# A change to a kernel

A Trainium2 kernel in raw Bass. Each change is traced through the code before it is run; then its result is given, and at the end why.

## The inputs

From the reference program:

~~~python
kernel_name = 'mk_sandwich_d2_jaxref_r4_1eff1b'
~~~

The reference program's inputs, by name, type and shape:

~~~text
L0_attn_x: float32 [8, 1024, 256]
L0_attn_Wq1: float32 [256, 256]
L0_attn_Wq2: float32 [256, 256]
L0_attn_Wk1: float32 [256, 256]
L0_attn_Wk2: float32 [256, 256]
L0_attn_Wv: float32 [256, 512]
L0_attn_Wo: float32 [512, 256]
L0_attn_lq1: float32 [16, 16]
L0_attn_lk1: float32 [16, 16]
L0_attn_lq2: float32 [16, 16]
L0_attn_lk2: float32 [16, 16]
L0_ffn_W1: float32 [1024, 256]
L0_ffn_b1: float32 [1024]
L0_ffn_W2: float32 [256, 1024]
L0_ffn_b2: float32 [256]
L1_attn_W1: float32 [256, 512]
L1_attn_b1: float32 [512]
L1_attn_W2: float32 [256, 256]
L1_attn_b2: float32 [256]
L1_attn_conv_shared_weight: float32 [16, 15]
L1_ffn_gate_w: float32 [16, 256]
L1_ffn_gate_b: float32 [16]
L1_ffn_We1: float32 [16, 256, 128]
L1_ffn_be1: float32 [16, 128]
L1_ffn_We2: float32 [16, 128, 256]
L1_ffn_be2: float32 [16, 256]
L1_ffn_We3: float32 [16, 256, 128]
L1_ffn_be3: float32 [16, 128]
L1_ffn_ws1: float32 [256, 256]
L1_ffn_bs1: float32 [256]
L1_ffn_ws2: float32 [256, 256]
L1_ffn_bs2: float32 [256]
L1_ffn_ws3: float32 [256, 256]
L1_ffn_bs3: float32 [256]
~~~

## The kernel

This version passes the check below. Parts that the changes do not touch are left out, as marked.

~~~python
import math
from contextlib import ExitStack
import concourse.bass as bass
from concourse import mybir
F32, BF16 = mybir.dt.float32, mybir.dt.bfloat16
ALU, ACT, AX = mybir.AluOpType, mybir.ActivationFunctionType, mybir.AxisListType
P = 128
B, S, E = 8, 1024, 256
H, D = 16, 16
VD = 2 * D
VC = VD
VO = VD + 1
EC = E // P
GT = 4
GN = GT * P
G = B * S // GN
GB = S // GN
SB = S // P
# ... lines 19 to 28 left out
MASKED = -1e30
BIG = 1e30
class Chain:
    def __init__(self, eng, sem, per_turn=0):
        self.eng, self.sem, self.per, self.base, self.n = eng, sem, per_turn, 0, 0
    def turn(self, g):
        assert self.n in (0, self.per), (self.n, self.per)
        self.base, self.n = g * self.per, 0
# ... lines 37 to 39 left out
    def wait(self):
        self.eng.wait_ge(self.sem, self.base + self.n)
# ... lines 42 to 60 left out
def wait_apart(eng, go, sem, value):
    if isinstance(value, int):
        eng.wait_ge(sem, value)
        return
    with eng.register() as count:
        eng.reg_mov(count, value)
        eng.wait_ge(go, 1)
        eng.wait_ge(sem, count)
class Mem:
    def __init__(self, nc, ctx, tag):
        self.nc, self.ctx, self.tag = nc, ctx, tag
    def sb(self, name, shape, dt=F32):
        return self.ctx.enter_context(self.nc.sbuf_tensor(f"{self.tag}_{name}", shape, dt))
    def ps(self, name, shape=(P, 512)):
        return self.ctx.enter_context(self.nc.psum_tensor(f"{self.tag}_{name}", list(shape), F32))
    def sem(self, name):
        return self.nc.semaphore(f"{self.tag}_{name}").__enter__()
    def sems(self, name, n):
        return [self.sem(f"{name}{i}") for i in range(n)]
def mean_var(v, chain, go, src, stats, mv, tiles):
    for t in range(tiles):
        chain.mark(v.bn_stats(stats[:, t, :], src(t)))
    wait_apart(v, go, chain.sem, chain.base + chain.n)
    for t in range(tiles):
        chain.mark(v.bn_aggr(mv[:, t, :], stats[:, t, :]))
    chain.wait()
def bcast(ap, shape):
    return ap.to_broadcast(shape)
def prepare(nc, I, C):
    with ExitStack() as ctx:
        t = Mem(nc, ctx, "pre")
        wload, small = t.sem("wload"), t.sem("small")
        zeroed, poolc, vec, acts, tot = (t.sem(n) for n in ("zeroed", "poolc", "vec", "acts", "tot"))
        ones = t.sb("ones", [P, P])
        part = t.sb("part", [P, 2])
        thr = C["thr"]
        lqk = t.sb("lqk", [P, 4, H * D])
        lsum = t.sb("lsum", [P, 2, H])
        fmax = t.sb("fmax", [P, EC])
        wmean = t.sb("wmean", [P, EC * H])
        centre = t.sem("centre")
        fsum = t.sb("fsum", [P, EC])
        psum = t.ps("tot")
        block = ctx.enter_context(nc.Block())
        @block.sync
        def _(sp):
            sp.dma_start(C["wqk"][:], I["wqk"].rearrange("m (c p) n -> p m c n", p=P)).then_inc(C["s_qkv"], 16)
            sp.dma_start(C["wv"][:], I["Wv"].rearrange("(c p) n -> p c n", p=P)).then_inc(C["s_qkv"], 16)
            sp.dma_start(C["w1t"][:], I["w1t"].rearrange("(c p) n -> p c n", p=P)).then_inc(wload, 16)
            sp.dma_start(C["w2t"][:], I["w2t"].rearrange("(c p) n -> p c n", p=P)).then_inc(wload, 16)
            for h in range(H):
                r = h * D % P
                sp.dma_start(C["filt"][r:r + D, h * D // P, :],
                             I["cw"][h, :].partition_broadcast(D)).then_inc(small, 16)
            for n, name in enumerate(("lq1", "lk1", "lq2", "lk2")):
                sp.dma_start(lqk[:, n, :], I[name].rearrange("h d -> (h d)").partition_broadcast(P)).then_inc(small, 16)
            sp.dma_start(C["fold"][:], I["fold"]).then_inc(small, 16)
        @block.gpsimd
# ... lines 119 to 139 stand in the diff
            nc.tensor.matmul(psum[:, 0:2], ones[:], part[:], start=True, stop=True).then_inc(tot, 1)
        @block.scalar
        def _(act):
            act.wait_ge(vec, 9)
            nc.scalar.activation(lsum[:], lsum[:], ACT.Exp).then_inc(acts, 1)
            for c in range(EC):
                nc.scalar.activation(C["filt"][:, c, :], C["filt"][:, c, :], ACT.Exp).then_inc(acts, 1)
        @block.vector
        def _(v):
            ch = Chain(v, vec)
            v.sem_inc(C["go"], 1)
            ch.mark(v.memset(ones[:], 1.0))
            v.wait_ge(C["s_qkv"], 32)
            wv = C["wv"][:].rearrange("p c (h v) -> p (c h) v", h=H)
            v.tensor_reduce(wmean[:], wv, AX.X, ALU.add).then_inc(centre, 1)
            v.wait_ge(centre, 1)
            v.tensor_scalar(wmean[:], wmean[:], 1.0 / VD, None, ALU.mult).then_inc(centre, 1)
            v.wait_ge(centre, 2)
            v.tensor_tensor(wv, wv, bcast(wmean[:].unsqueeze(2), [P, EC * H, VD]), ALU.subtract).then_inc(centre, 1)
            v.wait_ge(wload, 32)
            w = [C["w1t"][:].rearrange("p c n -> p (c n)"), C["w2t"][:].rearrange("p c n -> p (c n)")]
            for n in range(2):
                ch.mark(v.tensor_reduce(part[:, n:n + 1], w[n], AX.X, ALU.add, apply_absolute_value=True))
            assert ch.n == 3
            v.wait_ge(small, 16 * (H + 5))
            for n in range(2):
                ch.link(v.tensor_tensor(lqk[:, 2 * n, :], lqk[:, 2 * n, :], lqk[:, 2 * n + 1, :], ALU.mult))
                ch.mark(v.tensor_reduce(lsum[:, n, :], lqk[:, 2 * n, :].rearrange("p (h d) -> p h d", h=H), AX.X, ALU.add))
            ch.link(v.tensor_reduce(fmax[:], C["filt"][:], AX.X, ALU.max))
            assert ch.n == 8
            v.tensor_tensor(C["filt"][:], C["filt"][:], bcast(fmax[:].unsqueeze(2), [P, EC, K]), ALU.subtract).then_inc(vec, 1)
            ch.n += 1
            v.wait_ge(acts, 1 + EC)
            ch.link(v.tensor_tensor(lsum[:, 0, :], lsum[:, 1, :], lsum[:, 0, :], ALU.subtract))
            for b in range(B):
                ch.mark(v.tensor_scalar(C["neglam"][:, b * H:(b + 1) * H], lsum[:, 0, :], -LAM_INIT, None, ALU.add))
            ch.link(v.tensor_reduce(fsum[:], C["filt"][:], AX.X, ALU.add))
            ch.link(v.reciprocal(fsum[:], fsum[:]))
            ch.link(v.tensor_tensor(C["filt"][:], C["filt"][:], bcast(fsum[:].unsqueeze(2), [P, EC, K]), ALU.mult))
            v.wait_ge(tot, 1)
            ch.link(v.tensor_scalar(thr[:, :, 0], psum[:, 0:2], 1.0 / (FF * E), 1e-8, ALU.mult, ALU.max))
            ch.link(v.tensor_scalar(thr[:, :, 1], thr[:, :, 0], -0.5, None, ALU.mult))
            ch.link(v.tensor_scalar(thr[:, :, 0], thr[:, :, 0], 0.5, None, ALU.mult))
def later_weights(I, C):
    w = []
    for name, we, ws in (("xw1", "We1", "ws1"), ("xw3", "We3", "ws3")):
        for c in range(EC):
            w.append((C[name][:, c, 0:NE], I[we].rearrange("e (c p) n -> c p e n", p=P)[c], C["s_moe"]))
            w.append((C[name][:, c, NE:NX], I[ws].rearrange("(c p) (x n) -> c p x n", p=P, x=NSH)[c], C["s_moe"]))
    w += [(C["xw2"][:, 0:NE], I["We2"].rearrange("e p n -> p e n"), C["s_moe"]),
          (C["xw2"][:, NE:NX], I["ws2"].rearrange("(x p) n -> p x n", p=P), C["s_moe"]),
          (C["xb1"][:], I["xb1"], C["s_moe"]), (C["xb3"][:], I["xb3"], C["s_moe"]), (C["xb2"][:], I["be2"], C["s_moe"]),
          (C["bs2"][:], I["bs2"].partition_broadcast(P), C["s_moe"]),
          (C["gw"][:], I["gw"].rearrange("(c p) e -> p c e", p=P), C["s_moe"])]
    w += [(C["gb"][:, t], I["gb"].partition_broadcast(P), C["s_moe"]) for t in range(GT)]
    C["n_moe"] = 16 * len(w)
    w += [(C["wo"][:], I["Wo"].rearrange("(c p) n -> p c n", p=P), C["s_ffn"]), (C["b1"][:], I["b1"], C["s_ffn"]),
# ... lines 197 to 201 left out
def project(nc, I, C, x_in, parts, values):
    with ExitStack() as ctx:
# ... lines 204 to 255 left out
        def _(v):
# ... lines 257 to 259 left out
            def pre(g, r, uses):
                st.turn(g)
                v.wait_ge(x_loaded[r], 16 * uses)
                mean_var(v, st, C["go"], lambda t: x[:, r, t], stats, mv, GT)
                v.tensor_scalar(var[:], mv[:, :, 1], EPS, None, ALU.add).then_inc(var_ready, 1)
# ... lines 265 to 300 left out
                for t in range(GT):
                    act.wait_ge(v_ready, g * GT + t + 1)
                    act.activation(vs[:, r, :, t, 0:VC - 1], vp[t % 2][:].rearrange("p (h v) -> p h v", h=H)[:, :, 0:VC - 1],
                                   ACT.Copy).then_inc(v_copied, 1)
            xt_copy(0, 0)
            turns(act, G, 2, body)
        @block.tensor
        def _(pe):
            pe.wait_ge(C["s_qkv"], 32)
            def transposes(g):
                pe.wait_ge(xn_ready, g + 1)
                for c in range(EC):
                    for t in range(GT):
                        ins = nc.tensor.transpose(tp[c][:, t * P:(t + 1) * P], xn[:, t, c * P:(c + 1) * P], C["ident"][:])
                    ins.then_inc(tp_ready, 1)
            def body(g, i, r, left):
                pe.wait_ge(xt_ready, (g + 1) * EC)
                for n in range(NQ):
                    pe.wait_ge(qk_split, g * NQ + n + 1)
                    for c in range(EC):
                        ins = nc.tensor.matmul(qk[n % 4][:], C["wqk"][:, n // EC, c, n % EC * P:(n % EC + 1) * P],
                                               xt[:, r, c], start=(c == 0), stop=(c == EC - 1))
                    ins.then_inc(qk_ready, 1)
                if left:
                    transposes(g + 1)
                for t in range(GT):
                    pe.wait_ge(v_copied, g * GT + t + 1)
                    for c in range(EC):
                        ins = nc.tensor.matmul(vp[t % 2][:], xt[:, r, c, t * P:(t + 1) * P], C["wv"][:, c],
                                               start=(c == 0), stop=(c == EC - 1))
                    ins.then_inc(v_ready, 1)
            transposes(0)
            turns(pe, G, 2, body)
def attend(nc, I, C, parts, values, heads):
    PAIRS = [(0, 0), (0, 1), (1, 0), (1, 1), (0, 2), (2, 0)]
    KR = len(PAIRS) * D
    SL = 4
    T = B * H
    HB = GN // P
    SCALE = 1.0 / math.sqrt(D)
    OW = 2 * VO
    ST = [(half, j, mp, max(0, j - HB * half) * P) for half in (1, 0) for j in range(HB * (half + 1)) for mp in range(2)]
    NST = len(ST)
    at_st = {(half, j): n for n, (half, j, mp, off) in enumerate(ST) if mp}
    NSEL = 2 * 2 * HB
    ITEMS = [(mp, i) for mp in range(2) for k in range(HB) for i in (HB + k, k)]
    NI = len(ITEMS)
    ITEM_AT = [0, 1, 3, 4, 6, 8, 9, 10, 11, 12, 13, 15, 17, 18, 20, 23]
    LAG = 5
    PV1_AT = {min(at_st[1, j] + LAG - 1, NST - 1): j for j in range(1, SB, 2)}
    PV0_AT = {1 + j: j for j in range(1, HB, 2)}
    ROWS_AT = 1
    END1_AT = 3
    END0_AT = 12
    with ExitStack() as ctx:
        m = Mem(nc, ctx, "att")
# ... lines 357 to 363 stand in the diff
        rl = m.sb("rl", [P, HB, 2])
        o12 = m.sb("o12", [P, 2, HB, VD])
        ofin = m.sb("ofin", [P, 2, SB, VD])
        smax = [m.ps("smax_s"), m.ps("smax_b", (P, 1024))]
        tp = m.ps("tp")
        stp = [m.ps(f"st{i}") for i in range(2)]
        op = [m.ps(f"pv{i}") for i in range(2)]
        loaded, max_placed, o_stored = m.sems("loaded", SL), m.sems("max_placed", SL), m.sems("o_stored", 2)
        pv_done, o_copied = m.sems("pv_done", 2), m.sems("o_copied", 2)
        (ones_set, sm_ready, sm_reduced, mt_ready, mp_steps, mt_read, mp_ready, st_ready, exp_done, masked,
         ot_ready, ot_read, norm_steps, head_ready, rows_set) = (m.sem(n) for n in (
             "ones_set", "sm_ready", "sm_reduced", "mt_ready", "mp_steps", "mt_read", "mp_ready", "st_ready", "exp_done",
             "masked", "ot_ready", "ot_read", "norm_steps", "head_ready", "rows_set"))
        pd = parts.rearrange("k m (t d) n -> t k m d n", d=D)
        LOADS = 16 * (2 * len(PAIRS) + 1)
        PLACED = 16 * 3
        block = ctx.enter_context(nc.Block())
        @block.sync
        def _(sp):
            def load(t, s):
                for n, (a, b) in enumerate(PAIRS):
                    for side, part in ((0, a), (2, b)):
                        one = pd[t:t + 1, part, side:side + 2] if isinstance(t, int) else pd[bass.ds(t, 1), part, side:side + 2]
                        sp.dma_start(ops[n * D:(n + 1) * D, s, side:side + 2, :],
                                     one.rearrange("a m d n -> (a d) m n")).then_inc(loaded[s], 16)
                sp.dma_start(va[:, s].rearrange("p t v -> p (t v)"), at(values, t)).then_inc(loaded[s], 16)
            def place(t, s):
                sp.wait_ge(mp_ready, t + 1)
                for k in range(3):
                    sp.dma_start(ops[KR + k:KR + k + 1, s, 0:2, :], mpart[:, k, :]).then_inc(max_placed[s], 16)
            def store(t, q):
                sp.wait_ge(head_ready, 2 * (t + 1))
                sp.dma_start(at(heads, t), ofin[:, q].rearrange("p b v -> p (b v)")).then_inc(o_stored[q], 16)
            def body(t, i, r, left):
                if left >= 1:
                    place(t + 1, (r + 1) % SL)
                if left >= 3:
                    wait_pos(sp, pv_done[0], t)
                    load(t + 3, (r + 3) % SL)
                if not isinstance(t, int) or t:
                    store(t - 1, (r - 1) % 2)
                if isinstance(t, int) and t < SL:
                    for dst, src, sem in later[t::SL]:
                        sp.dma_start(dst, src).then_inc(sem, 16)
            later = later_weights(I, C)
            for t in range(3):
                load(t, t)
            sp.wait_ge(ones_set, 1)
            place(0, 0)
            turns(sp, T, SL, body)
            store(T - 1, (T - 1) % 2)
            for r in range(2):
                sp.wait_ge(o_stored[r], 16 * (T // 2))
        @block.tensor
        def _(pe):
            def max_item(t, s, n):
                mp, i = ITEMS[n]
                wait_pos(pe, sm_reduced, t * NI + n - 1)
# ... lines 422 to 431 stand in the diff
            def scores(t, s, n):
                half, j, mp, off = ST[n]
                wait_pos(pe, exp_done, t * NST + n - 1)
                nc.tensor.matmul(stp[n % 2][:, off:GN], ops[:, s, 2 + mp, j * P:(j + 1) * P],
                                 ops[:, s, mp, half * GN + off:(half + 1) * GN], start=True, stop=True).then_inc(st_ready, 1)
            def pv(t, s, half, j):
                last = HB * (half + 1) - 1
                if j == 1:
                    wait_pos(pe, o_copied[half], t)
                pe.wait_ge(exp_done, t * NST + at_st[half, j] + 1)
                if j >= HB * half:
                    pe.wait_ge(masked, t * NSEL + (1 - half) * 2 * HB + 2 * (j - HB * half + 1))
                for odd in range(2):
                    k = j - 1 + odd
                    off = max(0, k - HB * half) * P if k > 1 else 0
                    for mp in range(2):
                        row = (2 * odd + mp) * VC
                        ins = nc.tensor.matmul(op[half][row:row + VC, off:GN], va[:, s, k, :], pr[half][:, mp, k, off:GN],
                                               start=(j == 1), stop=(j == last), tile_position=(0, row))
                if j == last:
                    ins.then_inc(pv_done[half], 1)
            def end(t, half, mt):
                pe.wait_ge(o_copied[half], t + 1)
                wait_pos(pe, ot_read, 2 * t + (1 - half))
                if mt:
                    pe.wait_ge(mt_read, t + 3)
                for b in range(HB):
                    ins = nc.tensor.matmul(tp[:, b * OW:(b + 1) * OW], ot[half][:, b * P:(b + 1) * P], C["fold"][:],
                                           start=True, stop=True)
                ins.then_inc(ot_ready, 1)
            def body(t, i, r, left):
                s, s1, s2 = r, (r - 1) % SL, (r + 2) % SL
                first = isinstance(t, int) and t == 0
                pe.wait_ge(max_placed[s], PLACED * (i + 1))
                if left >= 2:
                    pe.wait_ge(loaded[s2], LOADS * (i + 1 + (r >= 2)))
                for n in range(NST):
                    scores(t, s, n)
                    if n == ROWS_AT and left >= 1:
                        wait_pos(pe, ot_read, 2 * (t - 1))
                        max_rows(t + 1)
                    if not first and n == END1_AT:
                        end(t - 1, 1, left >= 1)
                    if not first and n in PV0_AT:
                        pv(t - 1, s1, 0, PV0_AT[n])
                    if not first and n == END0_AT:
                        end(t - 1, 0, False)
                    if n in PV1_AT:
                        pv(t, s, 1, PV1_AT[n])
                    if left >= 2:
                        for k in range(NI):
                            if ITEM_AT[k] == n:
                                max_item(t + 2, s2, k)
            pe.wait_ge(rows_set, 1)
            pe.wait_ge(loaded[0], LOADS)
            for n in range(NI):
                max_item(0, 0, n)
            max_rows(0)
            pe.wait_ge(loaded[1], LOADS)
            pe.wait_ge(mt_read, 1)
            for n in range(NI):
                max_item(1, 1, n)
            turns(pe, T, SL, body)
            end(T - 1, 1, False)
            for j in range(1, HB, 2):
                pv(T - 1, (T - 1) % SL, 0, j)
            end(T - 1, 0, False)
        @block.scalar
        def _(act):
            def copy_o(t, half):
                act.wait_ge(pv_done[half], t + 1)
                wait_pos(act, ot_ready, 2 * t - half)
                act.activation(ot[half][:], op[half][:], ACT.Copy).then_inc(o_copied[half], 1)
            def body(t, i, r, left):
                for n, (half, j, mp, off) in enumerate(ST):
                    if j == 0 and mp == 0:
                        wait_pos(act, pv_done[half], t)
                    act.wait_ge(st_ready, t * NST + n + 1)
                    act.activation(pr[half][:, mp, j, off:GN], stp[n % 2][:, off:GN], ACT.Exp, scale=SCALE).then_inc(exp_done, 1)
                    if n == COPY0_AT and not (isinstance(t, int) and t == 0):
                        copy_o(t - 1, 0)
                copy_o(t, 1)
            COPY0_AT = 9
            turns(act, T, SL, body)
            copy_o(T - 1, 0)
        @block.gpsimd
        def _(pool):
            pool.memset(ops[KR:KR + 3, :, :, :].rearrange("p s m n -> p (s m n)"), 1.0).then_inc(ones_set, 1)
            def body(t, i, r, left):
                for n, (half, j, mp, off) in enumerate(ST):
                    if j >= HB * half:
                        wait_apart(pool, ones_set, exp_done, t * NST + n + 1)
                        d = pr[half][:, mp, j, off:off + P]
                        pool.affine_select(out=d, in_=d, compare_op=ALU.is_ge, fill=0.0, base=0,
                                           pattern=[[1, P]], channel_multiplier=-1).then_inc(masked, 1)
            turns(pool, T, SL, body)
        @block.vector
        def _(v):
            v.memset(pr[0][:, :, 1, 0:P], 0.0).then_inc(rows_set, 1)
            mc = Chain(v, mp_steps, 3)
# ... lines 532 to 540 stand in the diff
                v.tensor_scalar(mneg[:, 0], tp[0:2 * SB, 0:P], -1.0, None, ALU.mult).then_inc(mt_read, 1)
                v.wait_ge(mt_read, t + 1)
                if not isinstance(uses, int) or uses:
                    v.wait_ge(max_placed[s], PLACED * uses)
                mc.link(v.tensor_copy(mpart[:, 0], mneg[:, 0]))
                mc.link(v.tensor_tensor(mneg[:, 1], mneg[:, 0], mpart[:, 0], ALU.subtract))
                mc.link(v.tensor_copy(mpart[:, 1], mneg[:, 1]))
                v.tensor_tensor(mpart[:, 2], mneg[:, 1], mpart[:, 1], ALU.subtract).then_inc(mp_ready, 1)
            def norm(t, q, uses, half):
                k = 2 * t + (1 - half)
                nch.turn(k)
                v.wait_ge(ot_ready, k + 1)
                o = tp[:, 0:HB * OW].rearrange("p (b w) -> p b w", b=HB)
                nch.link(v.reciprocal(rl[:], o[:, :, VD:OW:VO]))
                lam = C["neglam"][:, t:t + 1] if isinstance(t, int) else C["neglam"][:, bass.ds(t, 1)]
                nch.mark(v.tensor_tensor(o12[:, 0], o[:, :, 0:VD], bcast(rl[:, :, 0:1], [P, HB, VD]), ALU.mult))
                nch.link(v.tensor_scalar(rl[:, :, 1], rl[:, :, 1], lam, None, ALU.mult))
                v.tensor_tensor(o12[:, 1], o[:, :, VO:VO + VD], bcast(rl[:, :, 1:2], [P, HB, VD]), ALU.mult).then_inc(ot_read, 1)
                v.wait_ge(ot_read, k + 1)
                wait_pos(v, o_stored[q], 16 * uses)
                v.tensor_tensor(ofin[:, q, half * HB:(half + 1) * HB], o12[:, 0], o12[:, 1], ALU.add).then_inc(head_ready, 1)
            def body(t, i, r, left):
                if left >= 1:
                    max_parts(t + 1, r, i + 1)
                for n in range(NI):
                    if left >= 2:
                        reduce_item(t + 2, n)
                    if n in NORM_AT and not (isinstance(t, int) and t == 0):
                        norm(t - 1, (r - 1) % 2, 2 * i + (r - 1) // 2, NORM_AT[n])
            NORM_AT = {3: 1, 10: 0}
            for n in range(NI):
                reduce_item(0, n)
            max_parts(0, 0, 0)
            for n in range(NI):
                reduce_item(1, n)
            turns(v, T, SL, body)
            for half in (1, 0):
                norm(T - 1, (T - 1) % 2, (T - 1) // 2, half)
class Power:
    def __init__(self, m, C):
        self.asked, self.told, self.C = m.sem("var_ready"), m.sem("rstd_ready"), C
    def request(self, ins):
        ins.then_inc(self.asked, 1)
    def receive(self, v, k):
        v.wait_ge(self.told, k + 1)
    def ask(self, v, ins, k):
        self.request(ins)
        self.receive(v, k)
    def serve(self, nc, pool, var, rstd, k):
        pool.wait_ge(self.asked, k + 1)
        nc.gpsimd.tensor_tensor(rstd, var, self.C["neghalf"][:, 0:var.shape[1]], ALU.pow).then_inc(self.told, 1)
def merge_and_ffn(nc, I, C, heads, x_in, x_out):
    HC = H * VD // P
    with ExitStack() as ctx:
        m = Mem(nc, ctx, "ffn")
        os_ = m.sb("os", [P, 2, H, GT, VD])
# ... lines 597 to 650 left out
        def _(pe):
            pe.wait_ge(C["s_ffn"], 48)
            def merge(g, base):
                pe.wait_ge(on_ready, g + 1)
                for c in range(HC):
                    wait_pos(pe, tp_copied, base + c - 1)
                    for t in range(GT):
                        ins = nc.tensor.transpose(tp[c % 2][:, t * P:(t + 1) * P], on[:, t, c * P:(c + 1) * P], C["ident"][:])
                    ins.then_inc(tp_ready, 1)
                for t in range(GT):
                    pe.wait_ge(tp_copied, base + HC)
# ... lines 662 to 667 left out
            def turn_x(g, base):
                pe.wait_ge(xn_ready, g + 1)
                for c in range(EC):
                    pe.wait_ge(tp_copied, base + HC + c - 1)
                    for t in range(GT):
                        ins = nc.tensor.transpose(tp[c % 2][:, t * P:(t + 1) * P], xn[:, t, c * P:(c + 1) * P], C["ident"][:])
# ... lines 674 to 699 left out
        def _(act):
# ... lines 701 to 704 left out
            def merged(base):
                for c in range(HC):
                    act.wait_ge(tp_ready, base + c + 1)
                    act.activation(mt[:, c], tp[c % 2][:], ACT.Copy).then_inc(tp_copied, 1)
            def x_group(base):
                for c in range(EC):
                    act.wait_ge(tp_ready, base + HC + c + 1)
# ... lines 712 to 728 left out
        def _(v):
# ... lines 730 to 733 left out
            def head_centre(g, r, uses):
# ... lines 735 to 738 left out
                hch.link(v.tensor_reduce(hm[:], src, AX.X, ALU.add))
# ... lines 740 to 742 left out
                hch.link(v.tensor_reduce(hv[:], sq[:], AX.X, ALU.add))
            def head_var():
                power.request(v.tensor_scalar(hv[:], hv[:], 1.0 / VD, EPS, ALU.mult, ALU.add))
# ... lines 746 to 754 left out
            def merged(g, r, uses, k):
# ... lines 756 to 759 left out
                mean_var(v, ach, C["go"], y, stats, mv, GT)
                power.ask(v, v.tensor_scalar(var[:], mv[:, :, 1], EPS, None, ALU.add), k)
# ... lines 762 to 769 left out
                v.tensor_tensor(x1[:, r], xs[:, r], yn[:], ALU.add).then_inc(x1_ready, 1)
                v.wait_ge(x1_ready, g + 1)
                mean_var(v, bch, C["go"], lambda t: x1[:, r, t], stats, mv, GT)
                power.ask(v, v.tensor_scalar(var[:], mv[:, :, 1], EPS, None, ALU.add), k + 1)
# ... lines 774 to 776 left out
            def finish_stats(g):
                cch.turn(g)
                wait_pos(v, out_ready, g)
                for n in range(2):
                    v.wait_ge(yo_ready, g * GT + 2 * n + 2)
                    v.tensor_tensor(yb[:, 2 * n:2 * n + 2], yo[n][:].rearrange("p (t e) -> p t e", t=2),
                                    bcast(C["b2"][:].unsqueeze(1), [P, 2, E]), ALU.add).then_inc(yo_read, 1)
                v.wait_ge(yo_read, 2 * g + 2)
                mean_var(v, cch, C["go"], lambda t: yb[:, t], stats, mv, GT)
                power.request(v.tensor_scalar(var[:], mv[:, :, 1], EPS, None, ALU.add))
            def finish(g, i, r, k):
# ... lines 788 to 792 left out
                v.tensor_tensor(xo[:, r], x1[:, r], yb[:], ALU.add).then_inc(out_ready, 1)
# ... lines 794 to 804 left out
            def ternary(n):
                w = C[("w1t", "w2t")[n]][:].rearrange("p c n -> p (c n)")
                tern.link(v.tensor_scalar(neg, w, C["thr"][:, n, 1:2], None, ALU.is_lt))
                tern.link(v.tensor_scalar(wt, w, C["thr"][:, n, 0:1], None, ALU.is_gt))
                tern.link(v.tensor_tensor(wt, wt, neg, ALU.subtract))
                tern.link(v.tensor_tensor(wt, wt, w, ALU.subtract))
                tern.link(v.tensor_tensor(w, w, wt, ALU.add))
# ... lines 812 to 823 left out
def convolve(nc, I, C, x_in, x_out):
# ... lines 825 to 830 left out
    with ExitStack() as ctx:
        m = Mem(nc, ctx, "cnv")
        xs, xn = m.sb("xs", [P, 2, SB, E]), m.sb("xn", [P, SB, E])
        xt = m.sb("xt", [P, EC, S])
        sg = m.sb("sg", [P, EC, S])
        gp = m.sb("gp", [P, 2, EC, S + 2 * PAD])
        acc = m.sb("acc", [P, EC, S])
        dg = m.sb("dg", [P, EC, NT, P])
        xo = m.sb("xo", [P, 2, SB, E])
        stats, mv, var, rstd = m.sb("stats", [P, SB, 6]), m.sb("mv", [P, SB, 2]), m.sb("var", [P, SB]), m.sb("rstd", [P, SB])
# ... lines 841 to 849 left out
        xg = x_in.rearrange("(b t p) e -> b p t e", p=P, t=SB)
        og = x_out.rearrange("(b t p) e -> b p t e", p=P, t=SB)
# ... lines 852 to 873 left out
        def _(pe):
            pe.wait_ge(C["s_conv"], 64)
            pe.wait_ge(edges, 2 + EC * NT)
            def gates(b):
# ... lines 878 to 880 left out
                for n, (c, h) in enumerate(TILES):
                    wait_pos(pe, tp_copied, b * NTL + n - 1)
                    for t in range(GT):
                        ins = nc.tensor.transpose(tp[n % 2][:, t * P:(t + 1) * P], xn[:, h * GT + t, c * P:(c + 1) * P], C["ident"][:])
# ... lines 885 to 901 left out
            def body(b, i, r, left):
# ... lines 903 to 905 left out
                for t in range(SB):
                    if t % 2 == 0:
                        wait_pos(pe, yo_read, b * (SB // 2) + t // 2 - 1)
# ... lines 909 to 931 left out
        def _(v):
# ... lines 933 to 936 left out
            v.memset(gp[:, :, :, PAD + S:].rearrange("p s c n -> p (s c) n"), 0.0).then_inc(edges, 1)
            for c in range(EC):
                for k in range(NT):
                    v.tensor_scalar(dg[:, c, k], C["ident"][:], C["filt"][:, c, k:k + 1], None, ALU.mult).then_inc(edges, 1)
            v.wait_ge(edges, 2 + EC * NT)
            pch, tch, ych = Chain(v, in_stats, 2 * SB), Chain(v, tap_done, (K - NT - 2) * NTL), Chain(v, out_stats, 3 * SB)
            def pre_stats(b, r, uses):
                pch.turn(b)
                v.wait_ge(x_loaded[r], 16 * uses)
                mean_var(v, pch, C["go"], lambda t: xs[:, r, t], stats, mv, SB)
                power.request(v.tensor_scalar(var[:], mv[:, :, 1], EPS, None, ALU.add))
            def pre(b, r, k):
                power.receive(v, k)
                for t in range(SB):
                    ins = v.tensor_scalar(xn[:, t], xs[:, r, t], mv[:, t, 0:1], rstd[:, t:t + 1], ALU.subtract, ALU.mult)
                ins.then_inc(xn_ready, 1)
            def glu(b, r, n):
# ... lines 954 to 957 left out
                v.scalar_tensor_tensor(out=gp[:, r, c, PAD + h * GN:PAD + (h + 1) * GN], in0=ap[:], scalar=C["cb1"][:, c:c + 1],
                                       in1=sg[:, c, h * GN:(h + 1) * GN], op0=ALU.add, op1=ALU.mult).then_inc(glu_done, 1)
            def tap_round(b, r, c, k):
                for h in range(GB):
# ... lines 962 to 967 left out
                    else:
                        v.wait_ge(tap_done, tch.base + (c * (VT - 2) + k - NT - 2) * GB + h + 1)
                    ins = v.scalar_tensor_tensor(out=a, in0=gp[:, r, c, h * GN + k:(h + 1) * GN + k],
                                                 scalar=C["filt"][:, c, k:k + 1], in1=tap[n][:] if k == NT else a,
                                                 op0=ALU.mult, op1=ALU.add)
# ... lines 973 to 978 left out
            def finish(b, i, r, k):
                ych.turn(b)
                v.wait_ge(x_stored[r], 16 * (i + 1))
                for n in range(SB // 2):
                    v.wait_ge(yo_ready, b * SB + 2 * n + 2)
                    v.tensor_tensor(xo[:, r, 2 * n:2 * n + 2], yo[n % 2][:].rearrange("p (t e) -> p t e", t=2),
                                    bcast(C["cb2"][:].unsqueeze(1), [P, 2, E]), ALU.add).then_inc(yo_read, 1)
                v.wait_ge(yo_read, (b + 1) * (SB // 2))
                mean_var(v, ych, C["go"], lambda t: xo[:, r, t], stats, mv, SB)
                power.ask(v, v.tensor_scalar(var[:], mv[:, :, 1], EPS, None, ALU.add), k)
                for t in range(SB):
                    ych.mark(v.tensor_scalar(xo[:, r, t], xo[:, r, t], mv[:, t, 0:1], rstd[:, t:t + 1], ALU.subtract, ALU.mult))
                ych.wait()
                v.tensor_tensor(xo[:, r], xs[:, r], xo[:, r], ALU.add).then_inc(out_ready, 1)
# ... lines 993 to 1012 left out
def experts(nc, I, C, x_in, x_out):
    NEXT_AT = 9
    with ExitStack() as ctx:
# ... lines 1016 to 1062 left out
        def _(pe):
            pe.wait_ge(C["s_moe"], C["n_moe"])
            def inputs(g, r):
                pe.wait_ge(xn_ready, g + 1)
                wait_pos(pe, be_read, 2 * g)
                for c in range(EC):
                    for t in range(GT):
                        ins = nc.tensor.transpose(tp[c][:, t * P:(t + 1) * P], xn[:, t, c * P:(c + 1) * P], C["ident"][:])
# ... lines 1071 to 1077 left out
            def routing(g, r):
                pe.wait_ge(comb_ready, g + 1)
                for t in range(GT):
                    ins = nc.tensor.transpose(tp[0][0:NE, t * P:(t + 1) * P], comb[:, r, t, 0:NE], C["ident"][:])
# ... lines 1082 to 1146 left out
        def _(v):
# ... lines 1148 to 1151 left out
            def pre_stats(g, r, uses):
                pch.turn(g)
                v.wait_ge(x_loaded[r], 16 * uses)
                mean_var(v, pch, C["go"], lambda t: xs[:, r, t], stats, mv, GT)
                power.request(v.tensor_scalar(var[:], mv[:, :, 1], EPS, None, ALU.add))
# ... lines 1157 to 1161 left out
            def shift(g):
# ... lines 1163 to 1165 left out
                rc.link(v.tensor_reduce(mx[:], logits, AX.X, ALU.max))
                v.tensor_tensor(lg[:], logits, bcast(mx[:].unsqueeze(2), [P, GT, NE]), ALU.subtract).then_inc(lg_shift, 1)
            def route(g, r):
                v.wait_ge(exp_done, g + 1)
                T3 = [P, GT, NE]
                rc.link(v.tensor_reduce(sm[:], ex[:], AX.X, ALU.add))
                rc.link(v.reciprocal(sm[:], sm[:]))
                rc.link(v.tensor_tensor(ex[:], ex[:], bcast(sm[:].unsqueeze(2), T3), ALU.mult))
                rc.link(v.tensor_tensor(sc[:], ex[:], C["gb"][:], ALU.add))
                s4 = sc[:].rearrange("p t (g e) -> p (t g) e", g=NG)
                rc.mark(v.tensor_tensor(pairs[:, :, 0:3], s4[:, :, 0:3], s4[:, :, 1:4], ALU.add))
                rc.mark(v.tensor_tensor(pairs[:, :, 3:5], s4[:, :, 0:2], s4[:, :, 2:4], ALU.add))
                rc.link(v.tensor_tensor(pairs[:, :, 5:6], s4[:, :, 0:1], s4[:, :, 3:4], ALU.add))
                rc.link(v.tensor_reduce(gs[:].rearrange("p t g -> p (t g)"), pairs[:], AX.X, ALU.max))
                def rank(val, n, one, two, out, tri):
# ... lines 1181 to 1185 left out
                    rc.link(v.tensor_tensor(one[:], one[:], two[:], ALU.add))
                    rc.link(v.tensor_reduce(out[:], one[:], AX.X, ALU.add))
# ... lines 1188 to 1191 left out
                rc.link(v.tensor_tensor(s5, s5, bcast(pen[:].unsqueeze(3), [P, GT, NG, EPG]), ALU.add))
# ... lines 1193 to 1195 left out
            def gate(g, x):
# ... lines 1197 to 1200 left out
                v.scalar_tensor_tensor(out=hh[:, x % 2], in0=h3[x % 2][:], scalar=C["xb3"][:, x:x + 1], in1=si[:, x % 2],
                                       op0=ALU.add, op1=ALU.mult).then_inc(h_done, 1)
            def add(g, r, x):
# ... lines 1204 to 1206 left out
                for t in range(GT):
                    if t % 2 == 0:
                        v.wait_ge(y_ready, GT * n + t + 2)
                    if x:
                        v.wait_ge(y_read, GT * (n - 1) + t + 1)
                    v.scalar_tensor_tensor(out=ya[:, t], in0=yp[t // 2][:, t % 2 * E:(t % 2 + 1) * E],
                                           scalar=comb[:, r, t, x:x + 1], in1=C["bs2"][:] if x == 0 else ya[:, t],
                                           op0=ALU.mult, op1=ALU.add).then_inc(y_read, 1)
            def finish(g, r, uses, k):
                ych.base, ych.n = g * ych.per, 2 * GT
                power.receive(v, k)
                for t in range(GT):
                    ych.mark(v.tensor_scalar(yb[:, t], ya[:, t], mv[:, t, 0:1], rstd[:, t:t + 1], ALU.subtract, ALU.mult))
                v.wait_ge(x_stored[r], 16 * uses)
                ych.wait()
                v.tensor_tensor(xo[:, r], xs[:, r], yb[:], ALU.add).then_inc(out_ready, 1)
            def body(g, i, r, left):
                v.wait_ge(comb_ready, g + 1)
                for x in range(NX):
                    gate(g, x)
                    if x:
                        add(g, r, x - 1)
                    if x in (4, 6):
                        n = (x - 4) // 2
                        v.wait_ge(be_ready, 2 * g + n + 1)
                        v.wait_ge(y_read, GT * (g * NX + x))
                        v.tensor_tensor(ya[:, 2 * n:2 * n + 2], ya[:, 2 * n:2 * n + 2],
                                        tp[1][:].rearrange("p (t e) -> p t e", t=2), ALU.add).then_inc(be_read, 1)
                        v.wait_ge(be_read, 2 * g + n + 1)
                    if x == 0 and not (isinstance(g, int) and g == 0):
                        finish(g - 1, (r - 1) % 2, i + r, 2 * g)
                    if x == 5 and left:
                        pre_stats(g + 1, (r + 1) % 2, i + 1 + r)
                    if x == 6 and left:
                        pre(g + 1, (r + 1) % 2, 1 + 2 * g)
                    if x == NEXT_AT + 1 and left:
                        shift(g + 1)
                    if x == NEXT_AT + 3 and left:
                        route(g + 1, (r + 1) % 2)
                add(g, r, NX - 1)
                v.wait_ge(y_read, GT * NX * (g + 1))
                ych.turn(g)
                mean_var(v, ych, C["go"], lambda t: ya[:, t], stats, mv, GT)
                power.request(v.tensor_scalar(var[:], mv[:, :, 1], EPS, None, ALU.add))
            pre_stats(0, 0, 1)
            pre(0, 0, 0)
            shift(0)
            route(0, 0)
            turns(v, G, 2, body)
            finish(G - 1, (G - 1) % 2, G // 2, 2 * G - 1)
def program(nc, I, out):
    with ExitStack() as ctx:
        m = Mem(nc, ctx, "c")
        C = {
            "wqk": m.sb("wqk", [P, MATS, EC, E]), "wv": m.sb("wv", [P, EC, H * VD]),
            "w1t": m.sb("w1t", [P, EC, FF]), "w2t": m.sb("w2t", [P, FM, E]),
            "wo": m.sb("wo", [P, H * VD // P, E]), "b1": m.sb("b1", [P, FM]), "b2": m.sb("b2", [P, E]),
# ... lines 1264 to 1270 stand in the diff
            "xb1": m.sb("xb1", [P, NX]), "xb3": m.sb("xb3", [P, NX]), "xb2": m.sb("xb2", [NE, E]), "bs2": m.sb("bs2", [P, E]),
            "gw": m.sb("gw", [P, EC, NE]), "gb": m.sb("gb", [P, GT, NE]),
        }
        parts = nc.dram_tensor("parts", (3, MATS, B * E, S), BF16, kind="Internal").ap()
        values = nc.dram_tensor("values", (B * H, P, SB * VC), F32, kind="Internal").ap()
        heads = nc.dram_tensor("heads", (B * H, P, SB * VD), F32, kind="Internal").ap()
        prepare(nc, I, C)
        project(nc, I, C, I["x"], parts, values)
        attend(nc, I, C, parts, values, heads)
        x2 = nc.dram_tensor("x2", (B * S, E), F32, kind="Internal").ap()
        x3 = nc.dram_tensor("x3", (B * S, E), F32, kind="Internal").ap()
        merge_and_ffn(nc, I, C, heads, I["x"], x2)
        convolve(nc, I, C, x2, x3)
        experts(nc, I, C, x3, out)
def layouts(a):
    import numpy as np
    c = np.ascontiguousarray
    by = lambda v, n: c(v.reshape(n, P).T)
    fold = np.zeros((2, 2, VC, 2, VO), np.float32)
    for mp in range(2):
        for n in range(VC - 1):
            fold[:, mp, n, mp, n] = 1
            fold[:, mp, n, mp, VD - 1] = -1
        fold[:, mp, VC - 1, mp, VD] = 1
    return {
        "fold": fold.reshape(P, 2 * VO),
        "x": c(a["L0_attn_x"].reshape(B * S, E)),
        "wqk": np.stack([a["L0_attn_Wq1"], a["L0_attn_Wq2"], a["L0_attn_Wk1"], a["L0_attn_Wk2"]]),
        "Wv": a["L0_attn_Wv"], "Wo": a["L0_attn_Wo"],
        "lq1": a["L0_attn_lq1"], "lk1": a["L0_attn_lk1"], "lq2": a["L0_attn_lq2"], "lk2": a["L0_attn_lk2"],
        "w1t": c(a["L0_ffn_W1"].T), "b1": by(a["L0_ffn_b1"], FM), "w2t": c(a["L0_ffn_W2"].T), "b2": a["L0_ffn_b2"],
        "cw1": a["L1_attn_W1"], "cb1": by(a["L1_attn_b1"], 2 * EC), "cw2": a["L1_attn_W2"], "cb2": a["L1_attn_b2"],
        "cw": a["L1_attn_conv_shared_weight"],
        "gw": c(a["L1_ffn_gate_w"].T), "gb": a["L1_ffn_gate_b"],
        "We1": a["L1_ffn_We1"], "We2": a["L1_ffn_We2"], "We3": a["L1_ffn_We3"],
        "ws1": a["L1_ffn_ws1"], "ws2": a["L1_ffn_ws2"], "ws3": a["L1_ffn_ws3"],
        "xb1": np.concatenate([c(a["L1_ffn_be1"].T), by(a["L1_ffn_bs1"], NSH)], axis=1),
        "xb3": np.concatenate([c(a["L1_ffn_be3"].T), by(a["L1_ffn_bs3"], NSH)], axis=1),
        "be2": a["L1_ffn_be2"], "bs2": a["L1_ffn_bs2"],
    }
def kernel(**inputs):
    import numpy as np
    import concourse.bacc as bacc
    from concourse.bass_utils import run_bass_kernel_spmd
    nc = bacc.Bacc("TRN2", target_bir_lowering=False, num_devices=1)
    arrays, aps = {}, {}
    for name, a in layouts({k: np.asarray(v) for k, v in inputs.items()}).items():
        arrays[f"in_{name}"] = np.ascontiguousarray(a)
        aps[name] = nc.dram_tensor(f"in_{name}", a.shape, mybir.dt.from_np(a.dtype), kind="ExternalInput").ap()
    out = nc.dram_tensor("out_x", (B * S, E), F32, kind="ExternalOutput").ap()
    program(nc, aps, out)
    r = run_bass_kernel_spmd(nc, [arrays], core_ids=[0])
    return r.results[0]["out_x"].reshape(B, S, E)
~~~

## The check

Each version is built for the chip and then run in the instruction-level simulator with its race detector on. The run must end, and the outputs must be finite and agree with the reference within bounds. A version can fail by a data race, a semaphore race, a deadlock, NaN or inf, wrong values, a read of memory that it has not written, or a refusal by the build. The simulator fills memory that was never written with NaN and refuses most reads of bytes that still belong to an earlier tile. The race detector takes semaphore waits and drains, with what follows from them, as order. Queue order serves between TensorE's matmuls and transposes, except in the row-tile case below; on another engine it does not order a compute instruction's write after an earlier compute instruction's read, whatever the distance. It also counts as data races, when nothing orders them, two engines on one PSUM bank and 32-partition quadrant, reads included; two matmuls from different row tiles of one tiling mode into one bank and quadrant; and two Pool instructions in which different Q7 cores both read or both write the same 16 partitions, the cores being counted from each operand's start partition. A wait on an engine's compute instruction covers its earlier compute instructions. Most reads of SBUF or PSUM bytes last written under another tensor's name are refused, padding included.

## Change 1, to the kernel above

~~~diff
--- before.py
+++ after.py
@@ -119,21 +119,19 @@
         def _(pool):
             pool.memset(C["ident"][:], 0.0).then_inc(zeroed, 1)
             pool.memset(C["mask"][:], 0.0).then_inc(zeroed, 1)
-            pool.memset(C["identb"][:], 0.0).then_inc(zeroed, 1)
             pool.memset(C["tri_g"][:], 1.0).then_inc(zeroed, 1)
             pool.memset(C["tri_e"][:], 1.0).then_inc(zeroed, 1)
             pool.memset(C["neghalf"][:], -0.5).then_inc(zeroed, 1)
-            pool.wait_ge(zeroed, 6)
-            for x in ("ident", "identb"):
-                pool.affine_select(out=C[x][:], in_=C[x][:], compare_op=ALU.not_equal, fill=1.0, base=0,
-                                   pattern=[[-1, P]], channel_multiplier=1).then_inc(poolc, 1)
-            pool.affine_select(out=C["mask"][:], in_=C["mask"][:], compare_op=ALU.is_ge, fill=MASKED, base=0,
+            pool.wait_ge(zeroed, 5)
+            pool.affine_select(out=C["ident"][:], in_=C["ident"][:], compare_op=ALU.not_equal, fill=1.0, base=0,
+                               pattern=[[-1, P]], channel_multiplier=1).then_inc(poolc, 1)
+            pool.affine_select(out=C["mask"][:, S - P:S], in_=C["mask"][:, S - P:S], compare_op=ALU.is_ge, fill=MASKED, base=0,
                                pattern=[[-1, P]], channel_multiplier=1).then_inc(poolc, 1)
             pool.affine_select(out=C["tri_g"][:], in_=C["tri_g"][:], compare_op=ALU.is_gt, fill=0.0, base=0,
                                pattern=[[1, NG], [-1, NG]], channel_multiplier=0).then_inc(poolc, 1)
             pool.affine_select(out=C["tri_e"][:], in_=C["tri_e"][:], compare_op=ALU.is_gt, fill=0.0, base=0,
                                pattern=[[1, NE], [-1, NE]], channel_multiplier=0).then_inc(poolc, 1)
-            pool.wait_ge(poolc, 5)
+            pool.wait_ge(poolc, 4)
         @block.tensor
         def _(pe):
             pe.wait_ge(vec, 3)
@@ -357,7 +355,7 @@
         ops = m.sb("ops", [KR + 3, SL, MATS, S], BF16)
         va = m.sb("va", [P, SL, SB, VC])
         pr = [m.sb("p0", [P, 2, HB, GN]), m.sb("p1", [P, 2, SB, GN])]
-        mcol = m.sb("mcol", [P, 2 * SB])
+        mcol, masked_s = m.sb("mcol", [P, 2 * SB]), m.sb("masked_s", [P, 2, S], BF16)
         mneg = m.sb("mneg", [2 * SB, 2, P])
         mpart = m.sb("mpart", [2 * SB, 3, P], BF16)
         ot = [m.sb("ot0", [P, GN]), m.sb("ot1", [P, GN])]
@@ -422,10 +420,9 @@
                 out, w = smax[i >= HB], (i + 1) * P
                 for c in range(0, w, GN):
                     k = min(GN, w - c)
-                    nc.tensor.matmul(out[:, c:c + k], ops[0:KR, s, mp, i * P:w], ops[0:KR, s, 2 + mp, c:c + k],
-                                     start=True, stop=(c + k < w))
-                nc.tensor.matmul(out[:, i * P:w], C["identb"][:], C["mask"][:], start=False, stop=True)\
-                    .then_inc(sm_ready, 1)
+                    ins = nc.tensor.matmul(out[:, c:c + k], ops[0:KR, s, mp, i * P:w], ops[0:KR, s, 2 + mp, c:c + k],
+                                           start=True, stop=True)
+                ins.then_inc(sm_ready, 1)
             def max_rows(t):
                 pe.wait_ge(sm_reduced, (t + 1) * NI)
                 nc.tensor.transpose(tp[0:2 * SB, 0:P], mcol[:], C["ident"][:]).then_inc(mt_ready, 1)
@@ -532,9 +529,10 @@
             nch = Chain(v, norm_steps, 3)
             def reduce_item(t, n):
                 mp, i = ITEMS[n]
-                v.wait_ge(sm_ready, t * NI + n + 1)
-                v.tensor_reduce(mcol[:, mp * SB + i:mp * SB + i + 1], smax[i >= HB][:, 0:(i + 1) * P], AX.X, ALU.max)\
-                    .then_inc(sm_reduced, 1)
+                w = (i + 1) * P
+                wait_apart(v, C["go"], sm_ready, t * NI + n + 1)
+                v.tensor_tensor_reduce(out=masked_s[:, n % 2, 0:w], in0=smax[i >= HB][:, 0:w], in1=C["mask"][:, S - w:S], scale=1.0, scalar=MASKED,
+                                       op0=ALU.add, op1=ALU.max, accum_out=mcol[:, mp * SB + i:mp * SB + i + 1]).then_inc(sm_reduced, 1)
             def max_parts(t, s, uses):
                 mc.turn(t)
                 v.wait_ge(mt_ready, t + 1)
@@ -1264,7 +1262,7 @@
             "cw1": m.sb("cw1", [P, EC, 2 * E]), "cw2": m.sb("cw2", [P, EC, E]), "cb1": m.sb("cb1", [P, 2 * EC]),
             "cb2": m.sb("cb2", [P, E]), "filt": m.sb("filt", [P, EC, K]), "neglam": m.sb("neglam", [P, B * H]),
             "ident": m.sb("ident", [P, P]), "fold": m.sb("fold", [P, 2 * VO]),
-            "thr": m.sb("thr", [P, 2, 2]), "identb": m.sb("identb", [P, P], BF16), "mask": m.sb("mask", [P, P], BF16),
+            "thr": m.sb("thr", [P, 2, 2]), "mask": m.sb("mask", [P, S], BF16),
             "tri_g": m.sb("tri_g", [P, NG, NG]), "tri_e": m.sb("tri_e", [P, NE, NE]), "neghalf": m.sb("neghalf", [P, H * GT]),
             "s_qkv": m.sem("s_qkv"), "s_ffn": m.sem("s_ffn"), "s_conv": m.sem("s_conv"), "s_moe": m.sem("s_moe"), "go": m.sem("go"),
             "xw1": m.sb("xw1", [P, EC, NX, INTER]), "xw3": m.sb("xw3", [P, EC, NX, INTER]), "xw2": m.sb("xw2", [P, NX, E]),
~~~

### Trace

1. The hunks, in order.
 - Pool, prepare: the `identb` memset and select are gone. `zeroed` goes from 6 to 5 and `poolc` from 5 to 4. The mask select now covers only `C["mask"][:, S - P:S]`.
 - attend buffers: new `masked_s`, [P, 2, S] BF16.
 - `max_item`: the matmul of `identb` by `mask` is gone, every chunk has start and stop true, and `sm_ready` moves to the last chunk.
 - `reduce_item`: `tensor_reduce` becomes `tensor_tensor_reduce`, reading `smax` and `mask`, writing `masked_s` and `mcol`, behind `wait_apart`.
 - program: `identb` is dropped and `mask` grows from [P, 128] to [P, 1024] BF16.

2. Pool counts. The memsets are ident, mask, tri_g, tri_e and neghalf, so `zeroed` reaches 5 and `pool.wait_ge(zeroed, 5)` waits for all of them. The selects are ident, mask, tri_g and tri_e, so `poolc` reaches 4 and matches `pool.wait_ge(poolc, 4)`. The mask select follows the full memset across a semaphore wait, and both start at partition 0, so each Q7 core keeps its own partitions. No other printed wait names either semaphore. The consumer is VectorE in a later Block. Pool's own wait holds the end of its prepare stream behind the selects, as it did for `ident`.

3. Does any reader of `identb` remain? The printed lines use it only in the removed matmul. Left-out lines cannot be checked. The conv, ffn and moe transposes that are printed use `C["ident"]`.

4. Does the mask line up? With value p - j >= 0, an element keeps 0 and otherwise becomes -1e30, so column j of the last 128 hides keys later than row p.
 - i = 0: w = 128, `mask[:, 896:1024]` is the triangle alone, against score columns 0:128.
 - i = 5: w = 768, `mask[:, 256:1024]`; relative columns 640:768 take the triangle, which is block 5, the diagonal block.
 - i = 7: w = 1024, the whole mask, with the triangle over columns 896:1024.
 The output rows come from `ops[.., mp, i*P:w]`, the queries of block i, so rows are queries and columns keys. The old matmul added the same triangle to `out[:, i * P:w]`. The result is equal.

5. Are all `smax` columns written before the read? For i = 3, w = 512: one chunk 0:512 into `smax_s`. For i = 4, w = 640: chunks 0:512 and 512:640, in separate banks of `smax_b`. For i = 7: 0:512 and 512:1024. Each starts with start=True, so it overwrites. A matmul stays inside one bank and no group is left open. `ins` is the last chunk. The Trainium skill's TensorE page states that matmuls complete in program order, so one increment covers both chunks.

6. Semaphore counts. One `sm_ready` and one `sm_reduced` per item are kept. Item (t=0, n=0) wants `sm_ready` 1, item (0, 15) wants 16, item (1, 0) wants 17, and item (5, 7) wants 88. PE item n waits `sm_reduced >= t*16 + n - 1`, so item n-2 has been reduced. ITEMS alternates HB+k and k, hence n and n-2 share a bank set while n and n-1 do not. PE therefore never writes a bank that VectorE still reads. `max_rows` still waits for (t+1)*16.

7. Is the new `masked_s` a hazard? Slot n % 2 is written by items n and n-2 on VectorE. Program order alone is not relied on. Reduction n-2 increments `sm_reduced`; PE's matmul n waits for that value; its `sm_ready` increment is what reduction n waits for. With n = 2: PE waits for 1, VectorE waits for 3. Across the turn, item (1, 0) uses slot 0, last used by (0, 14); PE waits for 16 + 0 - 1 = 15, which is item 14 finished. Since NI = 16 is even, the parity holds in every turn. The slots are separate bytes for n and n-1. Nothing reads `masked_s`, so no unwritten bytes matter.

8. `mcol`. Each item writes its own column mp*8 + i, all 16 per turn. PE's transpose reads it after 16*(t+1) reductions. The next overwrite, `reduce_item(t + 2, ..)` in `body(t)`, comes after `max_parts(t + 1, ..)`, which waits `mt_ready`, the transpose's completion. In the prologue `max_parts(0, 0, 0)` stands between turns 0 and 1. The column write is thus behind the read. Its former write is ordered by the chain of step 7.

9. `wait_apart` on VectorE. With an int it is a plain wait. In the loop it moves the count to a register, waits `go` >= 1 and then the real semaphore. `go` was incremented in prepare by `v.sem_inc(C["go"], 1)` and no printed line clears it, so it cannot block. The register is scoped and freed per call. The real wait comes last, right before the reduction.

10. Operand legality. `in0` is PSUM fp32 and `in1` is SBUF bf16: one PSUM tensor input, which the PSUM page's limit of one allows. Only one SBUF tensor input exists, so the quadrant hazard for two SBUF inputs does not arise; all start at partition 0. The outputs are in SBUF, with `accum_out` fp32 [P, 1]. Could the low-precision check bite because `out` is bf16? The accumulator is fp32 and the operation is max, not a sum. The Trainium skill does not say what the builder accepts for this instruction, so a small doubt stays.

11. Values. scale 1.0 leaves in0 + in1; the running max starts at MASKED, which is below every live score. Row p always has the diagonal, so the max is finite. If the max were taken after bf16 rounding, it would shift by about one part in 2^9. It is only the softmax offset, the same for numerator and row sum, so it cancels. -1e30 is representable in bf16, so no inf or NaN appears.

12. Space. Growth in attend is 2048 - 256 - 256 + 4096 = 5632 bytes per partition. attend's own tensors: ops 32768, va 4096, pr 49152, mcol 64, masked_s 4096, mneg 1024, mpart 768, ot 4096, rl 32, o12 1024, ofin 2048, together 99168. The C tensors depend on left-out FF, NE, NX, INTER and K. Assuming FF = 1024, NX = 18, INTER = 128 and K = 15 they come to about 103700, for a total near 203000 against about 212800 usable. About 10000 bytes would remain, but the constants are unseen. In the other phases growth is only 1536 bytes.

13. Neighbours of the new instruction: `max_parts` reads `tp`, and `norm` reads `tp` and writes its own tensors; neither touches `masked_s` or `mask`. Removing a PE matmul per item takes no wait with it, because the increment moved to the preceding matmul.

14. Weighing. No race, count or value fault was found. The riskiest new access is the rewriting of `masked_s[:, n % 2, 0:w]`, closed by `wait_pos(pe, sm_reduced, t * NI + n - 1)` together with the `sm_ready` wait. The remaining risk is a build refusal, over the instruction's operands or unseen space. The forecast is that the version passes.

Verdict before the run: it passes the check (chance of passing: 84 in 100).

### Result

The version passed the check. It also gave the right result on a Trainium2 chip.

## Why change 1 passed

A near version failed with a data race:

~~~text
RaceCondition: Single-core race (core 0)
WRITE(att_masked_s) without proper synchronization with prior op WRITE(att_masked_s) which is DVE instruction #621, but this WRITE is only synchronized with DVE instructions through #620.
[cut]
~~~

From that version to this one:

~~~diff
--- before.py
+++ after.py
@@ -356,5 +356,5 @@
         va = m.sb("va", [P, SL, SB, VC])
         pr = [m.sb("p0", [P, 2, HB, GN]), m.sb("p1", [P, 2, SB, GN])]
-        mcol, masked_s = m.sb("mcol", [P, 2 * SB]), m.sb("masked_s", [P, S], BF16)
+        mcol, masked_s = m.sb("mcol", [P, 2 * SB]), m.sb("masked_s", [P, 2, S], BF16)
         mneg = m.sb("mneg", [2 * SB, 2, P])
         mpart = m.sb("mpart", [2 * SB, 3, P], BF16)
@@ -532,5 +532,5 @@
                 w = (i + 1) * P
                 wait_apart(v, C["go"], sm_ready, t * NI + n + 1)
-                v.tensor_tensor_reduce(out=masked_s[:, 0:w], in0=smax[i >= HB][:, 0:w], in1=C["mask"][:, S - w:S], scale=1.0, scalar=MASKED,
+                v.tensor_tensor_reduce(out=masked_s[:, n % 2, 0:w], in0=smax[i >= HB][:, 0:w], in1=C["mask"][:, S - w:S], scale=1.0, scalar=MASKED,
                                        op0=ALU.add, op1=ALU.max, accum_out=mcol[:, mp * SB + i:mp * SB + i + 1]).then_inc(sm_reduced, 1)
             def max_parts(t, s, uses):
~~~

The easiest place to break is the scratch output `masked_s`, which nothing reads but every reduction overwrites. Before item n, `max_item` does `wait_pos(pe, sm_reduced, t * NI + n - 1)`, so its matmul starts after reduction n-2, and the reduction waits for that matmul's `sm_ready`. VectorE is thus ordered after reduction n-2 only. That wait suffices for the score banks, since `ITEMS` alternates between `smax_b` and `smax_s`.

`masked_s[:, n % 2, 0:w]` gives the scratch the same distance of two. NI is 16, so the parity carries across turns: item 0 of turn 1 waits, through PE, for 15 reductions, which include item 14, the last user of slot 0.

The near version had one slot, `masked_s[:, 0:w]`, so reduction n rewrote the bytes of n-1. Its message says so: the write conflicts with the prior write, DVE #621, and is synchronized only through #620, one instruction short. These are likely consecutive reductions; the message does not name the second instruction.

The deciding rule comes from the stated check: waits and drains, with what follows from them, not VectorE queue order, order two VectorE writes. The message agrees.

The trace in hindsight. The forecast was right. Step 7 decided it: it refused program order, followed `sm_reduced` to `sm_ready`, and found that reduction n is ordered after n-2, which matches two slots; its values (PE waits for 1 and VectorE for 3 at n = 2; 15 at the turn) recount correctly. The pass settles the doubt of step 10 over the builder's acceptance of the bf16 `out`, and that of step 12 over space. Step 12's figures for the C tensors rested on assumed FF, NX, INTER and K, while its 99168 and 5632 bytes recount correctly. Step 3 left unseen readers of `identb` open; the build settles that.

To carry over. When a reduction gains a full-width scratch output, check it for write after write between successive instructions on VectorE, and give it at least as many slots as the distance that the existing semaphore chain orders.
